# A change to a kernel

A Trainium2 kernel in raw Bass. Each change is traced through the code before it is run; then its result is given, and at the end why.

## The inputs

The reference program's inputs, by name, type and shape:

~~~text
L0_attn_x: float32 [8, 2048, 512]
L0_attn_Wq: float32 [512, 512]
L0_attn_Wk: float32 [512, 512]
L0_attn_Wv: float32 [512, 512]
L0_attn_Wo: float32 [512, 512]
L0_attn_Wg: float32 [512, 512]
L0_attn_Wb: float32 [512, 16]
L0_attn_cq_w: float32 [512, 4]
L0_attn_cq_b: float32 [512]
L0_attn_ck_w: float32 [512, 4]
L0_attn_ck_b: float32 [512]
L0_attn_cv_w: float32 [512, 4]
L0_attn_cv_b: float32 [512]
L0_attn_nw: float32 [32]
L0_ffn_weight: float32 [512, 512]
L0_ffn_bias: float32 [512]
~~~

## The kernel

This version passes the check below. Parts that the changes do not touch are left out, as marked.

~~~python
from contextlib import ExitStack
import concourse.bass as bass
from concourse import mybir
F32 = mybir.dt.float32
U32 = mybir.dt.uint32
ALU = mybir.AluOpType
ACT = mybir.ActivationFunctionType
AX_X = mybir.AxisListType.X
P = 128
D = 512
C = 32
H4 = P // C
Q4 = D // P
G = 256
NC = G // C
NT = G // P
# ... lines 17 to 22 stand in the diff
FP6_MAX = 7.5
EPS_MX = 1e-30
ROUND = 1.5 * 2.0 ** 20
class Signal:
    def __init__(self, sem, per, first_group=0):
        self.sem, self.per = sem, per
        self.credit = (SLACK + first_group) * per
    def after(self, group, n):
        k, c = group
        return k * (2 * self.per) + ((c + SLACK) * self.per + n)
def back(group, n):
    return (group[0], group[1] - n)
def parity(group):
    return group[1] % 2
def index(group):
    return group[0] * 2 + group[1]
def build(nc, x, Wq, Wk, Wv, Wo, Wg, Wb, cq_w, cq_b, ck_w, ck_b, cv_w, cv_b, nw, Wf, bias, out):
    groups = x.shape[0] * x.shape[1] // G
    with ExitStack() as ctx:
        def sb(name, shape, dt=F32):
            return ctx.enter_context(nc.sbuf_tensor(name, [P] + shape, dt))
        signals = []
        def signal(name, per, first_group=0):
            s = Signal(ctx.enter_context(nc.semaphore(name)), per, first_group)
            signals.append(s)
            return s
        def sem(name):
            return ctx.enter_context(nc.semaphore(name))
        w_proj = {n: sb("w_" + n, [Q4, D]) for n in "qkvg"}
        w_o = sb("w_o", [Q4, D])
        w_f = sb("w_f", [Q4, D])
        w_b = sb("w_b", [Q4, P])
        conv_w = sb("conv_w", [3, Q4, TAPS])
        conv_b = sb("conv_b", [3, Q4])
        nw_col = sb("nw_col", [1])
# ... lines 58 to 68 stand in the diff
        raw = [sb(f"raw{p}", [2, TAPS - 1 + G]) for p in range(2)]
        acc = [sb(f"acc{p}", [2, G]) for p in range(2)]
        hist = sb("hist", [BATCH, 3, Q4, TAPS - 1])
        kq = [sb(f"kq{p}", [2, Q4, G]) for p in range(2)]
# ... lines 73 to 79 left out
        neg_b = [sb(f"neg_b{p}", [Q4, NC]) for p in range(2)]
        ssq = sb("ssq", [Q4, NC])
        q_term = [sb(f"q_term{p}", [NC, Q4]) for p in range(2)]
        neg_b_gram = sb("neg_b_gram", [Q4 * NC, C])
        p_t = [sb(f"p_t{p}", [Q4, NC, C]) for p in range(2)]
        k_tok = [sb(f"k_tok{p}", [Q4, NC, C]) for p in range(2)]
        v_tok = sb("v_tok", [Q4, NC, C])
        a_v = [sb(f"a_v{p}", [Q4, NC, C]) for p in range(2)]
        inv = sb("inv", [C, C])
        outer = sb("outer", [16 * 16])
        inv_t = sb("inv_t", [Q4 * NC, C])
        state_all = sb("state_all", [BATCH, Q4, C])
        state = [sb(f"state{p}", [Q4, C]) for p in range(2)]
        z_scaled = sb("z_scaled", [Q4, C])
# ... lines 94 to 108 stand in the diff
        amax = sb("amax", [NT, D // C])
        scale_q = sb("scale_q", [NT, D // C])
        inv_scale = sb("inv_scale", [NT, D // C])
        x_d = sb("x_d", [NT, D])
        x_dt = sb("x_dt", [Q4, G])
        f_sb = sb("f_sb", [NT, D])
        norms = ["ln1", "lny", "ln2", "lnf"]
        bn = {n: sb("bn_" + n, [NT, 6]) for n in norms}
# ... lines 117 to 127 stand in the diff
        norm_made = {n: signal("norm_" + n, 6, f) for n, f in zip(norms, (0, -2, -2, -3))}
        rstd_made = {n: signal("rstd_" + n, 2, f) for n, f in zip(norms, (0, -2, -2, -3))}
        xt_full = signal("xt_full", 2)
# ... lines 131 to 137 stand in the diff
        o_full = signal("o_full", NC, -1)
        y_full = signal("y_full", 2, -2)
        dt_full = signal("dt_full", 2, -3)
        f_full = signal("f_full", 2, -3)
        xt_made = signal("xt_made", 2)
        tanh_made = signal("tanh_made", 1)
        raw_made = signal("raw_made", 6)
# ... lines 145 to 151 stand in the diff
        dt_made = signal("dt_made", 2, -3)
        hist_moved = signal("hist_moved", 12)
        conv_made = signal("conv_made", 36)
        scales_made = signal("scales_made", 8)
        gram_made = signal("gram_made", 8)
# ... lines 157 to 174 stand in the diff
        held = sem("held")
        weights_in = sem("weights_in")
        init_pool = sem("init_pool")
        init_dve = sem("init_dve")
        wq_chain = sem("wq_chain")
# ... lines 180 to 201 stand in the diff
            n = order.index(name)
            for b in range(4):
                names = order[:n] if b == 0 else order
# ... lines 205 to 209 left out
        ALL = ("front", "back", "tail", "last")
# ... lines 211 to 220 left out
        def last_front(group):
            return (0, min(group[1], groups - 1)) if isinstance(group[0], int) else group
# ... lines 223 to 234 left out
        def _(sp):
            for s in signals:
                if s.credit:
                    sp.sem_inc(s.sem, s.credit)
            sp.dma_start(x_in[:], rows(x_g, (0, 0))).then_inc(x_loaded.sem, 16)
# ... lines 240 to 246 stand in the diff
                sp.dma_start(conv_b[:, t], b.rearrange("(m p) -> p m", p=P), allow_slow_non_contiguous=True).then_inc(weights_in, 16)
            for h in range(H4):
                sp.dma_start(nw_col[C * h:C * h + C], nw.rearrange("(p o) -> p o", o=1)).then_inc(weights_in, 16)
# ... lines 250 to 255 left out
                sp.wait_ge(norm_made["ln1"].sem, norm_made["ln1"].after(i, 6))
# ... lines 257 to 282 left out
        def _(pe):
# ... lines 284 to 295 left out
            def open_bank(name, body, by_body):
                s, value = bank_before(name, body, by_body)
                pe.wait_ge(s.sem, value)
                return bank[bank_no[name]]
            def turn_x(g, n, body, by_body):
                b = open_bank(f"x{n}", body, by_body)
                pe.wait_ge(norm_made["ln1"].sem, norm_made["ln1"].after(g, 5 + n))
                for kc in range(Q4):
                    last = pe.transpose(b[:, P * kc:P * kc + P], x_n[:, n, P * kc:P * kc + P], ident[:])
                last.then_inc(xt_full.sem, 1)
            def project_beta(g, body, by_body):
# ... lines 307 to 338 stand in the diff
                        r = slice(C * h, C * h + C)
                        start = True if first is None else (first and q == 0)
                        last = pe.matmul(dst[r, C * q:C * q + C], lhs(r, q), rhs_of(r, q), start=start, stop=stop,
                                         skip_group_check=first is not None)
                return last
            def read_state(g, c):
                if c == 0:
                    pe.wait_ge(state_got.sem, state_got.after(g, 1))
                else:
# ... lines 348 to 369 stand in the diff
                    open_bank(f"y{n}", body, by_body)
                    pe.wait_ge(o_stat.sem, o_stat.after(g, 4))
                for kc in kcs:
                    last = pe.matmul(b[:], o_gated[:, kc, P * n:P * n + P], w_o[:, kc], start=(kc == 0), stop=(kc == Q4 - 1))
                if kcs[-1] == Q4 - 1:
                    last.then_inc(y_full.sem, 1)
            def turn_d(g, n, body, by_body):
                b = open_bank(f"d{n}", body, by_body)
                pe.wait_ge(quant_made.sem, quant_made.after(g, 10))
# ... lines 379 to 418 stand in the diff
            for half in range(2):
                for s in range(NT):
                    act.wait_ge(wt_full, NT * half + s + 1)
                    act.activation(w_f[:, :, P * (NT * half + s):P * (NT * half + s) + P],
                                   bank[s][:].rearrange("p (c o) -> p c o", c=Q4), ACT.Copy).then_inc(wt_moved, 1)
            act.wait_ge(init_dve, 1)
            act.wait_ge(init_pool, init_pool_steps)
# ... lines 426 to 434 stand in the diff
                act.wait_ge(scales_made.sem, scales_made.after(back(g, 1), 1))
                act.activation(beta_tanh[:], bank[bank_no["beta"]][:, 0:G], ACT.Tanh, scale=0.5).then_inc(tanh_made.sem, 1)
# ... lines 437 to 441 left out
            def first_tap(g, item):
                t, half = item // 2, item % 2
# ... lines 444 to 462 left out
            def square_of(g, t):
                act.wait_ge(silu_made.sem, silu_made.after(g, 2 * t + 2))
                if t == 0:
                    act.wait_ge(o_stat.sem, o_stat.after(back(g, 2), 1))
                else:
                    act.wait_ge(scales_made.sem, scales_made.after(g, 3))
                act.activation(square[:].rearrange("p q c t -> p q (c t)"), kq[parity(g)][:, t], ACT.Square).then_inc(square_made.sem, 1)
            def gate_silu(g, half):
                act.wait_ge(o_stat.sem, o_stat.after(back(g, 2), 4))
                act.wait_ge(gate_full.sem, gate_full.after(g, half + 1))
                act.activation(gate[parity(g)][:, 2 * half:2 * half + 2],
# ... lines 474 to 487 stand in the diff
                act.activation(y_sb[:, n], bank[bank_no[f"y{n}"]][:], ACT.Copy).then_inc(y_made.sem, 1)
# ... lines 489 to 544 stand in the diff
            dve.tensor_scalar(w_o[:], w_o[:], nw_col[:], None, ALU.mult)
            def per_block(view):
                return view[:, :, None].broadcast_to([P, view.shape[1], C])
            def quantise(src):
                blocks = "p s (b e) -> p (s b) e"
                flat = "p s b -> p (s b)"
                t, st = z_q[:].rearrange("p s n -> p (s n)"), step_q[:].rearrange("p s n -> p (s n)")
# ... lines 552 to 592 left out
            def norm_x_stats(g):
                for n in range(NT):
                    norm_stats("ln1", g, n, x_in, (x_loaded.sem, x_loaded.after(g, 16)))
            def norm_x(g):
                dve.wait_ge(xt_full.sem, xt_full.after(back(g, 1), 2))
                for n in range(NT):
                    normalise("ln1", g, n, x_n, x_in)
# ... lines 600 to 636 left out
            def query_term(g):
# ... lines 638 to 642 left out
                dve.tensor_scalar(q_term[parity(g)][:].rearrange("p c q -> p q c"), ssq[:], EPS_RMS * C,
                                  EPS_RMS * C * EPS_L2, ALU.mult, ALU.add).then_inc(s.sem, 1)
            def take_gram(g, q):
# ... lines 646 to 651 stand in the diff
                dve.tensor_tensor(p_t[parity(g)][:, q], b[:, :, 1], mask_incl[:, None, :].broadcast_to([P, NC, C]),
                                  ALU.mult).then_inc(gram_made.sem, 1)
            def turn_keys(g):
                dve.wait_ge(silu_made.sem, silu_made.after(g, 2))
                dve.wait_ge(s_full.sem, s_full.after(back(g, 2), NC))
                dve.transpose(k_tok[parity(g)][:].rearrange("p q c t -> p (q c t)"),
                              kq[parity(g)][:, 0].rearrange("p q t -> p (q t)")).then_inc(ktok_made.sem, 1)
# ... lines 659 to 668 stand in the diff
                n = C - 1 - j
                s = inv_step
# ... lines 671 to 679 left out
            def turn_inverse(g):
                dve.wait_ge(inv_step.sem, inv_step.after(g, 2 * (C - 2)))
                dve.wait_ge(u_full.sem, u_full.after(back(g, 1), NC))
                dve.transpose(inv_t[:].rearrange("p u i -> p i u"), inv[:]).then_inc(invt_made.sem, 1)
            def get_state(g):
                dve.wait_ge(state_put.sem, state_put.after(back(g, 1), 1))
                dve.tensor_scalar(state[0][:], state_all[:, slot(g)].rearrange("p o q v -> p (o q) v"), 1.0, None, ALU.mult).then_inc(state_got.sem, 1)
            def put_state(g):
                dve.wait_ge(state_made.sem, state_made.after(g, NC))
                dve.tensor_scalar(state_all[:, slot(g)].rearrange("p o q v -> p (o q) v"), state[0][:], 1.0, None, ALU.mult).then_inc(state_put.sem, 1)
            def make_rhs(g, c):
# ... lines 691 to 697 stand in the diff
                dve.wait_ge(s.sem, s.after(g, 2 * c + 1))
                dve.wait_ge(u_made.sem, u_made.after(g, c))
# ... lines 700 to 706 stand in the diff
                    dve.wait_ge(state_got.sem, state_got.after(g, 1))
# ... lines 708 to 714 stand in the diff
                dve.wait_ge(osq_made.sem, osq_made.after(g, 1))
                dve.tensor_reduce(o_mean[:].rearrange("p c q -> p (c q)"), square[:].rearrange("p a b v -> p (a b) v"),
                                  AX_X, ALU.add).then_inc(s.sem, 1)
                dve.wait_ge(s.sem, s.after(g, 1))
                dve.wait_ge(o_norm.sem, o_norm.after(back(g, 1), 1))
                dve.scalar_tensor_tensor(o_var[:], o_mean[:], 1.0 / C, q_term[parity(g)][:], ALU.mult, ALU.add)\
                   .then_inc(s.sem, 1)
            def turn_o(g):
# ... lines 723 to 729 stand in the diff
                dve.wait_ge(gate_made.sem, gate_made.after(g, 2))
                dve.wait_ge(y_full.sem, y_full.after(back(g, 1), 2))
                dve.tensor_tensor(o_gated[:], o_ch.rearrange("p q c t -> p q (c t)"), gate[parity(g)][:], ALU.mult)\
                   .then_inc(s.sem, 1)
            def norm_y_stats(g, n):
# ... lines 735 to 741 stand in the diff
                for n in part:
                    if n == 4:
                        dve.wait_ge(o_stat.sem, o_stat.after(g, 4))
                    if n == 0:
                        dve.wait_ge(norm_made["ln2"].sem, norm_made["ln2"].after(g, 6))
# ... lines 747 to 751 left out
            def add_bias(g, n):
                dve.wait_ge(stored.sem, stored.after(back(g, 1), 16))
                dve.wait_ge(f_full.sem, f_full.after(g, n + 1))
                dve.tensor_tensor(f_sb[:, n], bank[bank_no[f"f{n}"]][:], bias_row[:], ALU.add).then_inc(f_made.sem, 1)
                norm_stats("lnf", g, n, f_sb, (f_made.sem, f_made.after(g, n + 1)))
            norm_x_stats((0, 0))
            norm_x((0, 0))
# ... lines 759 to 847 stand in the diff
                s = rstd_made[name]
                pool.wait_ge(norm_made[name].sem, norm_made[name].after(g, 4))
# ... lines 850 to 853 left out
            def key_norms(g):
# ... lines 855 to 860 left out
            def blocks_times(dst, src, scale):
                return pool.tensor_tensor(dst.rearrange("p a b e -> p (a b) e"), src.rearrange("p a b e -> p (a b) e"),
                                          scale.rearrange("p a b -> p (a b)")[:, :, None].broadcast_to([P, Q4 * NC, C]), ALU.mult)
            def scale_values(g):
                s = kscale_made
                pool.wait_ge(s.sem, s.after(g, 2))
# ... lines 867 to 876 stand in the diff
                pool.tensor_tensor(o_rstd[:].rearrange("p c q -> p (c q)"), o_var[:].rearrange("p c q -> p (c q)"),
# ... lines 878 to 915 stand in the diff
        'L0_ffn_bias']
# ... lines 917 to 932 left out
~~~

## The check

Each version is built for the chip and then run in the instruction-level simulator with its race detector on. The run must end, and the outputs must be finite and agree with the reference within bounds. A version can fail by a data race, a semaphore race, a deadlock, NaN or inf, wrong values, a read of memory that it has not written, or a refusal by the build. The simulator fills memory that was never written with NaN and refuses most reads of bytes that still belong to an earlier tile.

## Change 1, to the kernel above

~~~diff
--- before.py
+++ after.py
@@ -17,6 +17,7 @@
 TAPS = 4
 BATCH = 8
 SLACK = 6
+BANKS = 5
 EPS_LN = 1e-5
 EPS_L2 = 1e-6
 EPS_RMS = 1e-5
@@ -58,11 +59,11 @@
         bias_row = sb("bias_row", [D])
         ident = sb("ident", [P])
         mask_incl = sb("mask_incl", [C])
-        mask_strict = sb("mask_strict", [C])
+        mask_rows = sb("mask_rows", [C])
         minus_half = sb("minus_half", [Q4 * NC])
         x_in = sb("x_in", [NT, D])
         x_n = sb("x_n", [NT, D])
-        x_t = [sb(f"x_t{p}", [Q4, G]) for p in range(2)]
+        x_t = sb("x_t", [Q4, G])
         beta_tanh = sb("beta_tanh", [G])
         beta_tok = sb("beta_tok", [NC, C])
         beta = sb("beta", [Q4, NC])
@@ -94,15 +95,15 @@
         rhs = sb("rhs", [Q4, C])
         u_sb = sb("u_sb", [Q4, C])
         gate = [sb(f"gate{p}", [Q4, G]) for p in range(2)]
-        o_tok = sb("o_tok", [NC, Q4, C])
+        o_tok = [sb(f"o_tok{p}", [NC, Q4, C]) for p in range(2)]
         o_mean = sb("o_mean", [NC, Q4])
         o_var = sb("o_var", [NC, Q4])
         o_rstd = sb("o_rstd", [NC, Q4])
-        o_scaled = sb("o_scaled", [NC, Q4, C])
+        o_scaled = v_tok[:].rearrange("p q c v -> p (q c v)").rearrange("p (c q v) -> p c q v", c=NC, q=Q4)
         o_gated = sb("o_gated", [Q4, G])
         x_res = sb("x_res", [NT, D])
         y_sb = sb("y_sb", [NT, D])
-        x_1 = sb("x_1", [NT, D])
+        x_1 = [sb(f"x_1{p}", [NT, D]) for p in range(2)]
         z_q = sb("z_q", [NT, D])
         step_q = sb("step_q", [NT, D])
         o_ch = step_q[:].rearrange("p s n -> p (s n)").rearrange("p (q c t) -> p q c t", q=Q4, c=NC)
@@ -117,11 +118,9 @@
         mv = {n: sb("mv_" + n, [NT, 2]) for n in norms}
         ve = {n: sb("ve_" + n, [NT]) for n in norms}
         rstd = {n: sb("rstd_" + n, [NT]) for n in norms}
-        bank = [ctx.enter_context(nc.psum_tensor(f"bank{b}", [P, D], F32)) for b in range(4)]
-        z_ps = ctx.enter_context(nc.psum_tensor("z_ps", [P, D], F32))
-        u_ps = ctx.enter_context(nc.psum_tensor("u_ps", [P, D], F32))
-        s_ps = ctx.enter_context(nc.psum_tensor("s_ps", [P, D], F32))
-        o_ps = ctx.enter_context(nc.psum_tensor("o_ps", [P, D], F32))
+        bank = [ctx.enter_context(nc.psum_tensor(f"bank{b}", [P, D], F32)) for b in range(BANKS)]
+        chain_ps = ctx.enter_context(nc.psum_tensor("chain_ps", [P, D], F32))
+        o_ps = [ctx.enter_context(nc.psum_tensor(f"o_ps{p}", [P, D], F32)) for p in range(2)]
         x_loaded = signal("x_loaded", 16)
         res_loaded = signal("res_loaded", 16)
         stored = signal("stored", 16)
@@ -131,7 +130,7 @@
         beta_full = signal("beta_full", 1)
         proj_full = signal("proj_full", 6)
         gram_full = signal("gram_full", 4)
-        gate_full = signal("gate_full", 2, -1)
+        gate_full = signal("gate_full", 2)
         z_full = signal("z_full", NC, -1)
         u_full = signal("u_full", NC, -1)
         s_full = signal("s_full", NC, -1)
@@ -145,7 +144,7 @@
         tap_made = signal("tap_made", 12)
         silu_made = signal("silu_made", 6)
         square_made = signal("square_made", 2)
-        gate_made = signal("gate_made", 2, -1)
+        gate_made = signal("gate_made", 2)
         o_made = signal("o_made", NC, -1)
         osq_made = signal("osq_made", 1, -2)
         y_made = signal("y_made", 2, -2)
@@ -157,18 +156,18 @@
         ktok_made = signal("ktok_made", 1)
         vtok_made = signal("vtok_made", 1)
         inv_begun = signal("inv_begun", 1)
-        inv_step = signal("inv_step", 2 * (C - 2), -1)
-        invt_made = signal("invt_made", 1, -1)
+        inv_step = signal("inv_step", 2 * (C - 2))
+        invt_made = signal("invt_made", 1)
         state_got = signal("state_got", 1, -1)
         state_put = signal("state_put", 1, -1)
         rhs_made = signal("rhs_made", 2 * NC, -1)
         u_made = signal("u_made", NC, -1)
         state_made = signal("state_made", NC, -1)
         o_stat = signal("o_stat", 4, -2)
-        quant_made = signal("quant_made", 10, -2)
+        quant_made = signal("quant_made", 10, -3)
         f_made = signal("f_made", 2, -3)
         kscale_made = signal("kscale_made", 3)
-        invt_masked = signal("invt_masked", 1, -1)
+        gram_masked = signal("gram_masked", Q4)
         o_norm = signal("o_norm", 2, -2)
         x1_made = signal("x1_made", 2, -2)
         out_made = signal("out_made", 2, -3)
@@ -180,22 +179,29 @@
         wt_full = sem("wt_full")
         wt_moved = sem("wt_moved")
         prepared = sem("prepared")
-        order = ["x0", "x1", "beta", "d0", "d1", "k0", "k1", "q0", "f0", "q1", "f1", "g0", "y0",
-                 "v0", "g1", "y1", "v1", "gram0", "gram1", "gram2", "gram3"]
-        bank_no = {name: n % 4 for n, name in enumerate(order)}
+        plan = ("x0 x1", "beta k0.0", "k0.1",
+                "k1.0 k1.1", "q0.0", "q0.1 d0 d1",
+                "q1.0", "q1.1 y0.0", "y0.1 y1.0",
+                "y1.1 v0.0", "v0.1", "gram0",
+                "gram1", "gram2", "gram3",
+                "v1.0", "v1.1 f0.0", "f0.1",
+                "f1.0", "f1.1 g0.0", "g0.1",
+                "g1.0", "g1.1", "")
+        order = list(dict.fromkeys(item.split(".")[0] for slot_items in plan for item in slot_items.split()))
+        bank_no = {name: n % BANKS for n, name in enumerate(order)}
         emptied = {"beta": (tanh_made, 0, 1)}
         for n in range(2):
             emptied[f"x{n}"] = (xt_made, 0, n + 1)
             emptied[f"d{n}"] = (dt_made, 3, n + 1)
             emptied[f"f{n}"] = (f_made, 3, n + 1)
             emptied[f"y{n}"] = (y_made, 2, n + 1)
-            emptied[f"g{n}"] = (gate_made, 1, n + 1)
+            emptied[f"g{n}"] = (gate_made, 0, n + 1)
             for t, name in enumerate("kqv"):
                 emptied[f"{name}{n}"] = (tap_made, 0, 2 * (2 * t + n) + 2)
         for n in range(4):
             emptied[f"gram{n}"] = (gram_made, 0, 2 * n + 2)
         stage_of = {"x": "front", "b": "front", "k": "front", "q": "front", "v": "front",
-                    "d": "last", "f": "last", "y": "tail", "g": "back"}
+                    "d": "last", "f": "last", "y": "tail", "g": "front"}
         def stage(name):
             return "front" if name.startswith("gram") else stage_of[name[0]]
         def bank_before(name, body, stages_by_body):
@@ -240,7 +246,7 @@
             for name, w in zip("qkvg", (Wq, Wk, Wv, Wg)):
                 sp.dma_start(w_proj[name][:], w.rearrange("(c p) n -> p c n", p=P)).then_inc(weights_in, 16)
             sp.dma_start(w_o[:], Wo.rearrange("(c p) n -> p c n", p=P)).then_inc(weights_in, 16)
-            sp.dma_start(x_t[0][:, :, :].rearrange("p a b -> p (a b)")[:, 0:Q4 * 16].rearrange("p (c h) -> p c h", c=Q4),
+            sp.dma_start(x_t[:].rearrange("p a b -> p (a b)")[:, 0:Q4 * 16].rearrange("p (c h) -> p c h", c=Q4),
                          Wb.rearrange("(c p) h -> p c h", p=P)).then_inc(weights_in, 16)
             for t, (w, b) in enumerate(((ck_w, ck_b), (cq_w, cq_b), (cv_w, cv_b))):
                 sp.dma_start(conv_w[:, t], w.rearrange("(m p) j -> p m j", p=P)).then_inc(weights_in, 16)
@@ -307,32 +313,28 @@
                 b = open_bank("beta", body, by_body)
                 pe.wait_ge(xt_made.sem, xt_made.after(g, 2))
                 for kc in range(Q4):
-                    last = pe.matmul(b[:, 0:G], w_b[:, kc], x_t[parity(g)][:, kc], start=(kc == 0), stop=(kc == Q4 - 1))
+                    last = pe.matmul(b[:, 0:G], w_b[:, kc], x_t[:, kc], start=(kc == 0), stop=(kc == Q4 - 1))
                 last.then_inc(beta_full.sem, 1)
             def project(name, half, part, g, body, by_body, full):
                 b = bank[bank_no[f"{name}{half}"]]
                 if part == 0:
                     open_bank(f"{name}{half}", body, by_body)
-                todo = [(m, kc) for m in range(2) for kc in range(Q4)]
-                for m, kc in todo[3 * part:3 * part + 3]:
-                    col = P * (2 * half + m)
-                    last = pe.matmul(b[:, G * m:G * m + G], w_proj[name][:, kc, col:col + P], x_t[parity(g)][:, kc],
+                col = P * (2 * half + part)
+                for kc in range(Q4):
+                    last = pe.matmul(b[:, G * part:G * part + G], w_proj[name][:, kc, col:col + P], x_t[:, kc],
                                      start=(kc == 0), stop=(kc == Q4 - 1))
-                if part == 2:
+                if part == 1:
                     last.then_inc(full.sem, 1)
-            def gram(q, cs, g, body, by_body):
-                b = bank[bank_no[f"gram{q}"]].rearrange("p (c a i) -> p c a i", c=NC, a=2)
-                if cs[0] == 0:
-                    open_bank(f"gram{q}", body, by_body)
-                    pe.wait_ge(silu_made.sem, silu_made.after(g, 4))
-                    pe.sem_inc(held, 1)
-                for c in cs:
+            def gram(q, g, body, by_body):
+                b = open_bank(f"gram{q}", body, by_body)[:].rearrange("p (c a i) -> p c a i", c=NC, a=2)
+                pe.wait_ge(silu_made.sem, silu_made.after(g, 4))
+                pe.sem_inc(held, 1)
+                for c in range(NC):
                     for h in range(H4):
                         r = slice(C * h, C * h + C)
                         last = pe.matmul(b[r, c], kq[parity(g)][r, 0, q, C * c:C * c + C],
                                          kq[parity(g)][r, :, q, C * c:C * c + C], start=True, stop=True)
-                if cs[-1] == NC - 1:
-                    last.then_inc(gram_full.sem, 1)
+                last.then_inc(gram_full.sem, 1)
             def tiles(dst, lhs, rhs_of, first=None, stop=True):
                 for q in range(Q4):
                     for h in range(H4):
@@ -348,22 +350,22 @@
                     pe.wait_ge(state_made.sem, state_made.after(g, c))
                 pe.sem_inc(held, 1)
                 key, st = kq[parity(g)], state[c % 2]
-                tiles(z_ps, lambda r, q: key[r, 0, q, C * c:C * c + C], lambda r, q: st[r, q]).then_inc(z_full.sem, 1)
-                pe.wait_ge(o_made.sem, o_made.after(g, c))
+                tiles(chain_ps, lambda r, q: key[r, 0, q, C * c:C * c + C], lambda r, q: st[r, q]).then_inc(z_full.sem, 1)
+                pe.wait_ge(o_made.sem, o_made.after(g, c - 1))
                 pe.sem_inc(held, 1)
-                tiles(o_ps, lambda r, q: key[r, 1, q, C * c:C * c + C], lambda r, q: st[r, q], first=True, stop=False)
+                tiles(o_ps[c % 2], lambda r, q: key[r, 1, q, C * c:C * c + C], lambda r, q: st[r, q], first=True, stop=False)
             def solve(g, c):
                 if c == 0:
-                    pe.wait_ge(invt_masked.sem, invt_masked.after(g, 1))
+                    pe.wait_ge(invt_made.sem, invt_made.after(g, 1))
                 pe.wait_ge(rhs_made.sem, rhs_made.after(g, 2 * c + 2))
                 pe.sem_inc(held, 1)
-                tiles(u_ps, lambda r, q: inv_t[r, q * NC + c], lambda r, q: rhs[r, q]).then_inc(u_full.sem, 1)
+                tiles(chain_ps, lambda r, q: inv_t[r, q * NC + c], lambda r, q: rhs[r, q]).then_inc(u_full.sem, 1)
             def update(g, c):
                 pe.wait_ge(u_made.sem, u_made.after(g, c + 1))
                 pe.sem_inc(held, 1)
                 p = parity(g)
-                tiles(s_ps, lambda r, q: k_tok[p][r, q, c], lambda r, q: u_sb[r, q]).then_inc(s_full.sem, 1)
-                tiles(o_ps, lambda r, q: p_t[p][r, q, c], lambda r, q: u_sb[r, q], first=False).then_inc(o_full.sem, 1)
+                tiles(chain_ps, lambda r, q: k_tok[p][r, q, c], lambda r, q: u_sb[r, q]).then_inc(s_full.sem, 1)
+                tiles(o_ps[c % 2], lambda r, q: p_t[p][r, q, c], lambda r, q: u_sb[r, q], first=False).then_inc(o_full.sem, 1)
             def project_out(g, n, kcs, body, by_body):
                 b = bank[bank_no[f"y{n}"]]
                 if kcs[0] == 0:
@@ -379,40 +381,41 @@
                 for kc in range(Q4):
                     last = pe.transpose(b[:, P * kc:P * kc + P], x_d[:, n, P * kc:P * kc + P], ident[:])
                 last.then_inc(dt_full.sem, 1)
-            def linear(g, n, body, by_body):
-                b = open_bank(f"f{n}", body, by_body)
-                pe.wait_ge(dt_made.sem, dt_made.after(g, n + 1))
-                for kc in range(Q4):
+            def linear(g, n, kcs, body, by_body):
+                b = bank[bank_no[f"f{n}"]]
+                if kcs[0] == 0:
+                    open_bank(f"f{n}", body, by_body)
+                    pe.wait_ge(dt_made.sem, dt_made.after(g, n + 1))
+                for kc in kcs:
                     last = pe.matmul(b[:], x_dt[:, kc, P * n:P * n + P], w_f[:, kc], start=(kc == 0), stop=(kc == Q4 - 1))
-                last.then_inc(f_full.sem, 1)
+                if kcs[-1] == Q4 - 1:
+                    last.then_inc(f_full.sem, 1)
             def body(i, stages, by_body):
                 g0, g1, g2, g3 = (back(i, n) for n in range(4))
-                front, rec, tail, end = (s in stages for s in ALL)
-                if front:
-                    turn_x(g0, 0, i, by_body)
-                    turn_x(g0, 1, i, by_body)
-                    project_beta(g0, i, by_body)
-                if end:
-                    turn_d(g3, 0, i, by_body)
-                    turn_d(g3, 1, i, by_body)
-                for name in order[5:17]:
-                    kind, half = name[0], int(name[1])
-                    if kind == "f" and end:
-                        linear(g3, half, i, by_body)
-                    elif kind == "y" and tail:
-                        project_out(g2, half, range(Q4), i, by_body)
-                    elif kind == "g" and rec:
-                        for part in range(3):
-                            project("g", half, part, g1, i, by_body, gate_full)
-                    elif kind in "kqv" and front:
-                        for part in range(3):
-                            project(kind, half, part, g0, i, by_body, proj_full)
                 for c in range(NC):
-                    for part, step in enumerate((read_state, solve, update)):
-                        if rec:
+                    for n, step in enumerate((read_state, solve, update)):
+                        if "back" in stages:
                             step(g1, c)
-                        if c < 4 and front:
-                            gram(c, ((0, 1, 2), (3, 4, 5), (6, 7))[part], g0, i, by_body)
+                        for item in plan[3 * c + n].split():
+                            name, _, part = item.partition(".")
+                            if stage(name) not in stages:
+                                continue
+                            kcs = range(2 * int(part), 2 * int(part) + 2) if part else None
+                            if name == "beta":
+                                project_beta(g0, i, by_body)
+                            elif name.startswith("gram"):
+                                gram(int(name[-1]), g0, i, by_body)
+                            elif name[0] == "x":
+                                turn_x(g0, int(name[1]), i, by_body)
+                            elif name[0] == "d":
+                                turn_d(g3, int(name[1]), i, by_body)
+                            elif name[0] == "f":
+                                linear(g3, int(name[1]), kcs, i, by_body)
+                            elif name[0] == "y":
+                                project_out(g2, int(name[1]), kcs, i, by_body)
+                            else:
+                                project(name[0], int(name[1]), int(part), g0, i, by_body,
+                                        gate_full if name[0] == "g" else proj_full)
             bodies(pe, body)
         @block.scalar
         def _(act):
@@ -426,9 +429,9 @@
             act.wait_ge(prepared, 1)
             act.wait_ge(weights_in, 16 * (n_weight_dmas + 1))
             def move_x(g, n):
-                act.wait_ge(gate_full.sem, gate_full.after(back(g, 2), 2))
+                act.wait_ge(gate_full.sem, gate_full.after(back(g, 1), 2))
                 act.wait_ge(xt_full.sem, xt_full.after(g, n + 1))
-                act.activation(x_t[parity(g)][:, :, P * n:P * n + P],
+                act.activation(x_t[:, :, P * n:P * n + P],
                                bank[bank_no[f"x{n}"]][:].rearrange("p (c t) -> p c t", c=Q4), ACT.Copy).then_inc(xt_made.sem, 1)
             def beta_half_tanh(g):
                 act.wait_ge(beta_full.sem, beta_full.after(g, 1))
@@ -474,14 +477,14 @@
                                bank[bank_no[f"g{half}"]][:].rearrange("p (m t) -> p m t", m=2), ACT.Silu).then_inc(gate_made.sem, 1)
             def move_o(g, c):
                 if c == 0:
-                    act.wait_ge(o_norm.sem, o_norm.after(back(g, 1), 2))
+                    act.wait_ge(o_norm.sem, o_norm.after(back(g, 2), 2))
                 act.wait_ge(o_full.sem, o_full.after(g, c + 1))
-                act.activation(o_tok[:, c], o_ps[:, 0:P].rearrange("p (q v) -> p q v", q=Q4), ACT.Copy).then_inc(o_made.sem, 1)
+                act.activation(o_tok[parity(g)][:, c], o_ps[c % 2][:, 0:P].rearrange("p (q v) -> p q v", q=Q4), ACT.Copy).then_inc(o_made.sem, 1)
             def square_o(g):
                 act.wait_ge(o_made.sem, o_made.after(g, NC))
                 act.wait_ge(scales_made.sem, scales_made.after(last_front(back(g, -1)), 7))
                 act.activation(square[:].rearrange("p a b v -> p (a b v)"),
-                               o_tok[:].rearrange("p c q v -> p (c q v)"), ACT.Square).then_inc(osq_made.sem, 1)
+                               o_tok[parity(g)][:].rearrange("p c q v -> p (c q v)"), ACT.Square).then_inc(osq_made.sem, 1)
             def move_y(g, n):
                 act.wait_ge(x1_made.sem, x1_made.after(back(g, 1), n + 1))
                 act.wait_ge(y_full.sem, y_full.after(g, n + 1))
@@ -489,56 +492,65 @@
             def body(i, stages, by_body):
                 g0, g1, g2, g3 = (back(i, n) for n in range(4))
                 front, rec, tail, end = (s in stages for s in ALL)
+                def move_os(cs):
+                    if rec:
+                        for c in cs:
+                            move_o(g1, c)
+                if front:
+                    move_x(g0, 0)
+                    move_x(g0, 1)
                 if tail:
                     square_o(g2)
                 if front:
-                    move_x(g0, 0)
-                    move_x(g0, 1)
                     beta_half_tanh(g0)
+                    first_tap(g0, 0)
+                    first_tap(g0, 1)
+                    silu(g0, 0)
                 if end:
                     move_d(g3, 0)
                     move_d(g3, 1)
                 if front:
-                    first_tap(g0, 0)
-                    first_tap(g0, 1)
-                    silu(g0, 0)
                     first_tap(g0, 2)
                     silu(g0, 1)
                     square_of(g0, 0)
+                move_os(range(0, 2))
+                if front:
                     first_tap(g0, 3)
                     silu(g0, 2)
-                if rec:
-                    gate_silu(g1, 0)
                 if tail:
                     move_y(g2, 0)
                 if front:
-                    first_tap(g0, 4)
                     silu(g0, 3)
-                if rec:
-                    gate_silu(g1, 1)
                 if tail:
                     move_y(g2, 1)
-                if front:
+                move_os(range(2, 3))
+                if front:
+                    first_tap(g0, 4)
+                    square_of(g0, 1)
+                move_os(range(3, 4))
+                if front:
+                    silu(g0, 4)
                     first_tap(g0, 5)
-                    silu(g0, 4)
+                move_os(range(4, 6))
+                if front:
                     silu(g0, 5)
-                for c in range(NC):
-                    if c == 1 and front:
-                        square_of(g0, 1)
-                    if rec:
-                        move_o(g1, c)
+                    gate_silu(g0, 0)
+                move_os(range(6, 7))
+                if front:
+                    gate_silu(g0, 1)
+                move_os(range(7, 8))
             bodies(act, body)
         @block.vector
         def _(dve):
-            for t in (x_t[1], inv, k_tok[1], p_t[1], kq[1], a_v[1], neg_b[1], state_all, hist, o_tok, gate[0],
-                      x_res, x_1, w_b):
+            for t in (inv_t, k_tok[1], p_t[1], kq[1], a_v[1], neg_b[1], state_all, hist, o_tok[0], o_tok[1], gate[0], gate[1],
+                      x_res, x_1[0], x_1[1], z_q, w_b):
                 dve.memset(t[:], 0.0)
             dve.memset(q_term[0][:], 1.0)
             dve.memset(q_term[1][:], 1.0)
             dve.drain().then_inc(init_dve, 1)
             dve.wait_ge(init_dve, 1)
             dve.wait_ge(weights_in, 16 * n_weight_dmas)
-            wb_in = x_t[0][:].rearrange("p a b -> p (a b)")[:, 0:Q4 * 16].rearrange("p (c q h) -> p c h q", c=Q4, q=Q4)
+            wb_in = x_t[:].rearrange("p a b -> p (a b)")[:, 0:Q4 * 16].rearrange("p (c q h) -> p c h q", c=Q4, q=Q4)
             wb_out = w_b[:].rearrange("p c (h r) -> p c h r", h=H4)
             for kc in range(Q4):
                 dve.tensor_copy(wb_out[:, kc, :, 0:Q4], wb_in[:, kc])
@@ -646,6 +658,7 @@
                 b = bank[bank_no[f"gram{q}"]][:].rearrange("p (c a i) -> p c a i", c=NC, a=2)
                 dve.wait_ge(gram_full.sem, gram_full.after(g, q + 1))
                 dve.wait_ge(scales_made.sem, scales_made.after(g, 6))
+                dve.wait_ge(inv_begun.sem, inv_begun.after(back(g, 1), 1))
                 dve.tensor_tensor(neg_b_gram[:, NC * q:NC * q + NC], b[:, :, 0], per_block(neg_b[parity(g)][:, q]),
                                   ALU.mult).then_inc(gram_made.sem, 1)
                 dve.wait_ge(o_full.sem, o_full.after(back(g, 2), NC))
@@ -659,10 +672,12 @@
             def turn_values(g):
                 dve.wait_ge(silu_made.sem, silu_made.after(g, 6))
                 dve.wait_ge(kscale_made.sem, kscale_made.after(back(g, 1), 3))
+                dve.wait_ge(o_stat.sem, o_stat.after(back(g, 2), 3))
                 dve.transpose(v_tok[:].rearrange("p q c t -> p (q c t)"),
                               v_ch[:].rearrange("p q t -> p (q t)")).then_inc(vtok_made.sem, 1)
             def begin_inverse(g):
-                dve.wait_ge(gram_made.sem, gram_made.after(g, 8))
+                dve.wait_ge(gram_masked.sem, gram_masked.after(g, Q4))
+                dve.wait_ge(invt_made.sem, invt_made.after(back(g, 1), 1))
                 dve.transpose(inv[:].rearrange("p i j -> p j i"),
                               neg_b_gram[:].rearrange("p u j -> p j u")).then_inc(inv_begun.sem, 1)
             def eliminate(g, j):
@@ -691,7 +706,7 @@
                 p, s = parity(g), rhs_made
                 dve.wait_ge(z_full.sem, z_full.after(g, c + 1))
                 dve.wait_ge(s.sem, s.after(g, 2 * c))
-                dve.tensor_tensor(z_scaled[:], z_ps[:, 0:P].rearrange("p (q v) -> p q v", q=Q4), per_block(neg_b[p][:, :, c]),
+                dve.tensor_tensor(z_scaled[:], chain_ps[:, 0:P].rearrange("p (q v) -> p q v", q=Q4), per_block(neg_b[p][:, :, c]),
                                   ALU.mult).then_inc(s.sem, 1)
                 if c == 0:
                     dve.wait_ge(kscale_made.sem, kscale_made.after(g, 3))
@@ -700,7 +715,7 @@
                 dve.tensor_tensor(rhs[:], a_v[p][:, :, c], z_scaled[:], ALU.add).then_inc(s.sem, 1)
             def make_u(g, c):
                 dve.wait_ge(u_full.sem, u_full.after(g, c + 1))
-                dve.tensor_tensor(u_sb[:], u_ps[:, 0:P].rearrange("p (q v) -> p q v", q=Q4), rhs[:], ALU.add)\
+                dve.tensor_tensor(u_sb[:], chain_ps[:, 0:P].rearrange("p (q v) -> p q v", q=Q4), rhs[:], ALU.add)\
                    .then_inc(u_made.sem, 1)
             def make_state(g, c):
                 if c == 0:
@@ -708,7 +723,7 @@
                 else:
                     dve.wait_ge(state_made.sem, state_made.after(g, c))
                 dve.wait_ge(s_full.sem, s_full.after(g, c + 1))
-                dve.tensor_tensor(state[(c + 1) % 2][:], s_ps[:, 0:P].rearrange("p (q v) -> p q v", q=Q4), state[c % 2][:],
+                dve.tensor_tensor(state[(c + 1) % 2][:], chain_ps[:, 0:P].rearrange("p (q v) -> p q v", q=Q4), state[c % 2][:],
                                   ALU.add).then_inc(state_made.sem, 1)
             def o_variance(g):
                 s = o_stat
@@ -723,7 +738,7 @@
                 s = o_stat
                 dve.wait_ge(o_norm.sem, o_norm.after(g, 2))
                 dve.wait_ge(quant_made.sem, quant_made.after(back(g, 1), 9))
-                dve.transpose(o_ch.rearrange("p q c t -> p c q t"), o_scaled[:]).then_inc(s.sem, 1)
+                dve.transpose(o_ch.rearrange("p q c t -> p c q t"), o_scaled).then_inc(s.sem, 1)
             def gate_o(g):
                 s = o_stat
                 dve.wait_ge(s.sem, s.after(g, 3))
@@ -735,7 +750,7 @@
                 norm_stats("lny", g, n, y_sb, (y_made.sem, y_made.after(g, n + 1)))
             def norm_x1_stats(g):
                 for n in range(NT):
-                    norm_stats("ln2", g, n, x_1, (x1_made.sem, x1_made.after(g, n + 1)))
+                    norm_stats("ln2", g, n, x_1[parity(g)], (x1_made.sem, x1_made.after(g, n + 1)))
             def quantise_part(g, part):
                 s = quant_made
                 steps = quantise(z_q)
@@ -759,89 +774,89 @@
             def body(i, stages, by_body):
                 g0, g1, g2, g3 = (back(i, n) for n in range(4))
                 front, rec, tail, end = (s in stages for s in ALL)
-                elim = (range(1, 6), range(6, 11), range(11, 16), range(16, 21), range(21, 26), range(26, C - 1))
-                if tail:
-                    o_variance(g2)
-                if front:
-                    make_beta(g0)
-                for n in range(6):
-                    if rec:
-                        for j in elim[n]:
-                            eliminate(g1, j)
-                    if front:
-                        convolve(g0, n)
-                    if n == 1 and tail:
+                def front_part(n):
+                    if n == 4:
+                        make_beta(g0)
+                        norm_x_stats(back(g0, -1))
+                    if n in (5, 7, 8, 9):
+                        convolve(g0, {5: 0, 7: 1, 8: 2, 9: 3}[n])
+                    if n == 9:
+                        turn_keys(g0)
+                    if n == 10:
+                        key_scales(g0)
+                    if n in (11, 12, 13, 14):
+                        take_gram(g0, n - 11)
+                    if n == 12:
+                        query_term(g0)
+                    if n == 14:
+                        convolve(g0, 4)
+                    if n == 15:
+                        begin_inverse(g0)
+                    if n == 17:
+                        convolve(g0, 5)
+                    if n == 19:
+                        turn_values(g0)
+                    if n == 20:
+                        norm_x(back(g0, -1))
+                    eliminated = {15: 1, 16: 4, 17: 6, 18: 10, 19: 12, 20: 15, 21: 20, 22: 26, 23: C - 1}
+                    if n in eliminated:
+                        for j in range(eliminated.get(n - 1, 1), eliminated[n]):
+                            eliminate(g0, j)
+                def tail_part(n):
+                    if n == 3:
+                        o_variance(g2)
+                    if n == 6:
                         turn_o(g2)
                         gate_o(g2)
-                    if n in (2, 3) and end:
-                        add_bias(g3, n - 2)
-                if rec:
-                    turn_inverse(g1)
-                    get_state(g1)
-                if end:
-                    normalise("lnf", g3, 0, f_sb, f_sb)
-                    normalise("lnf", g3, 1, f_sb, f_sb)
-                for c in range(NC):
-                    if rec:
-                        make_rhs(g1, c)
-                    if c == 0 and front:
-                        key_scales(g0)
-                    if c == 1 and tail:
-                        norm_y_stats(g2, 0)
-                        norm_y_stats(g2, 1)
-                    if c == 4 and tail:
-                        norm_x1_stats(g2)
-                    if c == 5 and tail:
-                        quantise_part(g2, range(0, 4))
-                    if c == 6 and tail:
-                        quantise_part(g2, range(6, 8))
-                    if c == 7 and tail:
-                        quantise_part(g2, range(9, 10))
-                    if rec:
-                        make_u(g1, c)
-                    if c == 0 and front:
-                        turn_values(g0)
-                    if c == 2 and tail:
+                    if n in (10, 11):
+                        norm_y_stats(g2, n - 10)
+                    if n == 13:
                         normalise("lny", g2, 0, y_sb, y_sb)
                         normalise("lny", g2, 1, y_sb, y_sb)
-                    if 1 <= c < 5 and front:
-                        take_gram(g0, c - 1)
-                    if c == 5 and tail:
-                        quantise_part(g2, range(4, 6))
-                    if c == 6 and tail:
-                        quantise_part(g2, range(8, 9))
-                    if c == 7 and front:
-                        begin_inverse(g0)
-                    if rec:
-                        make_state(g1, c)
-                    if c == 1 and front:
-                        query_term(g0)
-                    if c == 3 and front:
-                        turn_keys(g0)
-                    if c == 4 and tail:
-                        normalise("ln2", g2, 0, z_q, x_1)
-                        normalise("ln2", g2, 1, z_q, x_1)
-                    if c == 5 and front:
-                        norm_x_stats(back(g0, -1))
-                    if c == 6 and front:
-                        norm_x(back(g0, -1))
+                    if n == 16:
+                        norm_x1_stats(g2)
+                    if n == 18:
+                        normalise("ln2", g2, 0, z_q, x_1[parity(g2)])
+                        normalise("ln2", g2, 1, z_q, x_1[parity(g2)])
+                def last_part(n):
+                    if n < 4:
+                        quantise_part(g3, (range(0, 4), range(4, 7), range(7, 9), range(9, 10))[n])
+                    if n in (18, 20):
+                        add_bias(g3, (n - 18) // 2)
+                    if n == 22:
+                        normalise("lnf", g3, 0, f_sb, f_sb)
+                        normalise("lnf", g3, 1, f_sb, f_sb)
+                if rec:
+                    get_state(g1)
+                for c in range(NC):
+                    for n, step in enumerate((make_rhs, make_u, make_state)):
+                        if rec:
+                            step(g1, c)
+                        if end:
+                            last_part(3 * c + n)
+                        if tail:
+                            tail_part(3 * c + n)
+                        if front:
+                            front_part(3 * c + n)
                 if rec:
                     put_state(g1)
+                if front:
+                    turn_inverse(g0)
             bodies(dve, body)
         @block.gpsimd
         def _(pool):
             for t, value in ((ident, 0.0), (mask_incl, 1.0), (minus_half, -0.5)):
                 pool.memset(t[:], value).then_inc(init_pool, 1)
-            pool.memset(mask_strict[:], 1.0).then_inc(init_pool, 1)
+            pool.memset(mask_rows[:], 1.0).then_inc(init_pool, 1)
             pool.wait_ge(init_pool, 4)
             pool.affine_select(out=ident[:], in_=ident[:], compare_op=ALU.not_equal, fill=1.0, base=0,
                                pattern=[[-1, P]], channel_multiplier=1).then_inc(init_pool, 1)
-            for mask, base in ((mask_incl, 0), (mask_strict, -1)):
+            for mask, base, sign in ((mask_incl, 0, 1), (mask_rows, -1, -1)):
                 for h in range(H4):
                     r = slice(C * h, C * h + C)
-                    pool.wait_ge(init_pool, 5 + h + (H4 if mask is mask_strict else 0))
+                    pool.wait_ge(init_pool, 5 + h + (H4 if mask is mask_rows else 0))
                     pool.affine_select(out=mask[r], in_=mask[r], compare_op=ALU.is_ge, fill=0.0, base=base,
-                                       pattern=[[1, C]], channel_multiplier=-1).then_inc(init_pool, 1)
+                                       pattern=[[sign, C]], channel_multiplier=-sign).then_inc(init_pool, 1)
             pool.wait_ge(init_pool, init_pool_steps)
             pool.wait_ge(init_dve, 1)
             def make_rstd(name, g):
@@ -867,10 +882,10 @@
                 pool.wait_ge(vtok_made.sem, vtok_made.after(g, 1))
                 pool.wait_ge(rhs_made.sem, rhs_made.after(back(g, 2), 2 * NC))
                 blocks_times(a_v[parity(g)][:], v_tok[:], a_scale[:]).then_inc(s.sem, 1)
-            def mask_inverse(g):
-                pool.wait_ge(invt_made.sem, invt_made.after(g, 1))
-                pool.tensor_tensor(inv_t[:], inv_t[:], mask_strict[:, None, :].broadcast_to([P, Q4 * NC, C]), ALU.mult)\
-                    .then_inc(invt_masked.sem, 1)
+            def mask_gram(g, q):
+                pool.wait_ge(gram_made.sem, gram_made.after(g, 2 * q + 1))
+                m = neg_b_gram[:, NC * q:NC * q + NC]
+                pool.tensor_tensor(m, m, mask_rows[:, None, :].broadcast_to([P, NC, C]), ALU.mult).then_inc(gram_masked.sem, 1)
             def scale_o(g):
                 s = o_norm
                 pool.wait_ge(o_stat.sem, o_stat.after(g, 2))
@@ -878,38 +893,42 @@
                                    minus_half[:], ALU.pow).then_inc(s.sem, 1)
                 pool.wait_ge(s.sem, s.after(g, 1))
                 pool.wait_ge(o_stat.sem, o_stat.after(back(g, 1), 3))
-                blocks_times(o_scaled[:], o_tok[:], o_rstd[:]).then_inc(s.sem, 1)
+                pool.wait_ge(kscale_made.sem, kscale_made.after(last_front(back(g, -1)), 3))
+                blocks_times(o_scaled, o_tok[parity(g)][:], o_rstd[:]).then_inc(s.sem, 1)
             def add_residual(g):
                 pool.wait_ge(res_loaded.sem, res_loaded.after(g, 16))
-                pool.wait_ge(norm_made["ln2"].sem, norm_made["ln2"].after(back(g, 1), 6))
+                pool.wait_ge(out_made.sem, out_made.after(back(g, 2), 2))
                 for n in range(NT):
                     pool.wait_ge(norm_made["lny"].sem, norm_made["lny"].after(g, 5 + n))
-                    pool.tensor_tensor(x_1[:, n], y_sb[:, n], x_res[:, n], ALU.add).then_inc(x1_made.sem, 1)
+                    pool.tensor_tensor(x_1[parity(g)][:, n], y_sb[:, n], x_res[:, n], ALU.add).then_inc(x1_made.sem, 1)
             def add_x1(g):
                 for n in range(NT):
                     pool.wait_ge(norm_made["lnf"].sem, norm_made["lnf"].after(g, 5 + n))
-                    pool.tensor_tensor(f_sb[:, n], f_sb[:, n], x_1[:, n], ALU.add).then_inc(out_made.sem, 1)
+                    pool.tensor_tensor(f_sb[:, n], f_sb[:, n], x_1[parity(g)][:, n], ALU.add).then_inc(out_made.sem, 1)
             make_rstd("ln1", (0, 0))
             def body(i, stages, by_body):
                 g0, g1, g2, g3 = (back(i, n) for n in range(4))
                 front, rec, tail, end = (s in stages for s in ALL)
                 if tail:
                     scale_o(g2)
+                if front:
+                    key_norms(g0)
+                    mask_gram(g0, 0)
+                    mask_gram(g0, 1)
+                if tail:
+                    make_rstd("lny", g2)
+                if front:
+                    mask_gram(g0, 2)
+                    mask_gram(g0, 3)
+                if tail:
+                    add_residual(g2)
+                    make_rstd("ln2", g2)
+                if front:
+                    make_rstd("ln1", back(g0, -1))
+                    scale_values(g0)
                 if end:
                     make_rstd("lnf", g3)
-                if rec:
-                    mask_inverse(g1)
-                if end:
                     add_x1(g3)
-                if front:
-                    key_norms(g0)
-                    scale_values(g0)
-                if tail:
-                    make_rstd("lny", g2)
-                    add_residual(g2)
-                    make_rstd("ln2", g2)
-                if front:
-                    make_rstd("ln1", back(g0, -1))
             bodies(pool, body)
 _INS = ['L0_attn_x', 'L0_attn_Wq', 'L0_attn_Wk', 'L0_attn_Wv', 'L0_attn_Wo', 'L0_attn_Wg', 'L0_attn_Wb', 'L0_attn_cq_w',
         'L0_attn_cq_b', 'L0_attn_ck_w', 'L0_attn_ck_b', 'L0_attn_cv_w', 'L0_attn_cv_b', 'L0_attn_nw', 'L0_ffn_weight',
~~~

### Trace

1. The hunks in order.
 - BANKS = 5.
 - mask_rows replaces mask_strict; x_t becomes single.
 - o_tok and x_1 are doubled; o_scaled aliases v_tok.
 - PSUM becomes 5 bank tiles, chain_ps and two o_ps.
 - gate_full, gate_made, inv_step and invt_made move to first group 0; quant_made moves to -3; gram_masked replaces invt_masked.
 - plan and order are new; g moves to the front stage.
 - The Wb staging DMA goes to x_t.
 - PE: project has two parts, gram takes one step, the chain uses chain_ps and o_ps[c % 2], and the body follows plan.
 - ACT: move_x waits on back(g, 1), move_o uses parities, and the body interleaves `move_os`.
 - DVE: memset list, take_gram, turn_values and begin_inverse waits, a slot-based body.
 - Pool: mask_rows, mask_gram, scale_o, add_residual, add_x1, new body order.

2. PSUM size: 5 + 1 + 2 = 8 tiles of [P, 512] fp32, 2 KiB each. The Trainium skill's PSUM page gives 8 banks of 2 KiB per partition, so they fit exactly. Order is x0 x1 beta k0 k1 q0 d0 d1 q1 y0 y1 v0 gram0-3 v1 f0 f1 g0 g1, 21 names. Banks: x0 0, k1 4, q0 0, d0 1, y0 4, gram3 0, g1 0. First appearance in plan is also opening order on PE.

3. Does chain_ps get overwritten while read? z(c) is read by make_rhs, and solve waits rhs_made 2c+2. u is read by make_u, and update waits u_made c+1. s is read by make_state, and read_state(c+1) waits state_made c+1. At c = 0, state_got follows state_put, which follows state_made NC. Every reuse is covered.

4. Is o_ps reused safely? `pe.wait_ge(o_made.sem, o_made.after(g, c - 1))`: c=0 requires seven moves of the previous group, whose c=6 used o_ps[0]; c=1 requires eight; c=2 requires move_o(0) of this group; c=7 requires six moves. As data ordering this is right. It also makes PE depend on ACT within a body, taken up in step 8.

5. Masking: base -1, pattern +(-1) per column and channel_multiplier +1 keep p > col, so neg_b_gram[i, u, j] keeps i > j. The transposed inverse was formerly masked col > p, the same triangle. outer is 16*16, which suits products of n rows by j columns, but the elimination lines are left out. mask_gram waits gram_made 2q+1; begin_inverse waits gram_masked 4 and invt_made of the previous group; take_gram waits inv_begun of the previous group. inv_t is rewritten after u_full(g-1, 8). Elimination covers 1..30 (3+2+4+2+3+5+6+5 = 30 steps), matching 2*(C-2) increments.

6. v_tok as o_scaled: scale_o(g2) waits kscale_made(g1, 3), so the values were read. turn_values(g0) waits o_stat(g2, 3), so turn_o has finished. o_tok is reused after o_norm(g3, 2), and x_1 after out_made two groups back. For group -2 that last value is (-4+6)*2+2 = 6, equal to the credit (6-3)*2 = 6. z_q, inv_t, both gates, both o_tok and both x_1 are memset for the negative groups. x_t is refilled only after gate_full of the previous group, its last reader.

7. Pool order: add_residual(g2) now precedes add_x1(g3). Could SP issue the residual load only after storing g3? The SP lines are left out, so this stays undecided.

8. Can the engines finish one body with front and back both in stages? Slots are 3c + n.
 - PE slot 6 is read_state(g1, 2): it waits state_made 2, issues z(2), then waits o_made.after(g1, 1). Credit is (6-1)*8 = 40; for g1 = (0, -1) the target is 5*8+1 = 41. Nothing but move_o(g1, 0) supplies it.
 - ACT order is move_x, square_o, beta_half_tanh, first_tap 0 and 1, silu 0, move_d, first_tap 2, `silu(g0, 1)`, `square_of(g0, 0)`, and only then `move_os(range(0, 2))`. square_of(g0, 0) itself waits silu_made.after(g0, 2), two finished silus.
 - silu(g0, 1) takes item 1, the second half of k. conv_made has 36 increments, six for each of six items, and first_tap supplies only the first of TAPS = 4 taps. The silu wait line is left out, but the activation of item 1 requires DVE's remaining taps, convolve(g0, 1).
 - DVE: `if n in (5, 7, 8, 9): convolve(g0, {5: 0, 7: 1, 8: 2, 9: 3}[n])`. Item 1 is at slot 7, c=2, n=1. The loop runs `step(g1, c)` first, here make_u(g1, 2), which waits u_full.after(g1, 3).
 - u_full 3 comes from solve(g1, 2), PE slot 7, behind the o_made wait of slot 6.

9. Does a different order break the circle? ACT and DVE queues are strict FIFO in the TensorE page of the Trainium skill, so move_o(0) cannot pass silu(1), nor can convolve 1 pass make_u(2). PE pulls only weight loads ahead; its matmuls stay in program order, and solve(2) also sits behind an explicit wait. The cycle is: PE waits for move_o(0), ACT for convolve 1, DVE for u(2), PE for itself. The older version put all six convolutions before the chain and had no such loop.

10. Do later places repeat it? PE slot 9 needs moves 0 and 1, the same ACT position. Slot 12 needs move_o(2), behind silu 3, from convolve 3 at DVE slot 9, earlier than slot 12. Slot 15 needs move_o(3) behind square_of 1, whose scales come at DVE slot 10. Slot 18 needs move_o(4), behind silu 4 from slot 14 and tap 5 from PE slot 16. Slot 21 needs move_o(5), in the same ACT batch. These close. Only the batch before slots 6 and 9 is placed too late.

11. Weighing: buffer reuse, masks and credits hold where printed. The cycle at slot 6 does not depend on timing and is met in the first body with both stages. Its one unseen link is silu's wait on the convolution, which the data flow requires. The SP order is a possible second hang of the same kind. The forecast is that the run will stop with PE on o_made, ACT on the convolution of item 1 and DVE on u_full.

Verdict before the run: it deadlocks (chance of passing: 9 in 100).

### Result

The version deadlocked.

~~~text
DeadlockException: Deadlock detected!
simulate(): machine quiescent with 8 timeline(s) still parked — deadlock:
  Core 0: PE waits for ACT, ACT waits for DVE, DVE waits for PE.
  The program has branches, so an instruction said to be still to come may never run.
  Core 0: PE is stuck at I-603 (EventSemaphore, just before kernel.py:343): o_made (Sem130) is 40 and must be >= 41. ACT I-3328 (Activation, kernel.py:482) would add 1, but comes 4 instructions after I-3318, where ACT is stuck; 23 more instructions would add to it.
  Core 0: ACT is stuck at I-3318 (Activation, kernel.py:465): conv_made (Sem135) is 222 and must be >= 228. DVE I-3911 (TensorScalarPtr, kernel.py:628) adds 1 on each pass of its loop, and DVE is stuck in that loop at I-3955; 71 more instructions would add to it.
  Core 0: DVE is stuck at I-3955 (TensorTensor, kernel.py:718): u_full (Sem117) is 42 and must be >= 43. PE I-392 (Matmult, kernel.py:343) adds 1 on each pass of its loop, and PE is stuck in that loop at I-603; 23 more instructions would add to it.
  Core 0: SP is stuck at I-133 (DMACopy, kernel.py:263): norm_ln1 (Sem103) is 46 and must be >= 48. DVE I-3867 (BNStats, kernel.py:593) adds 1 on each pass of its loop, and DVE is stuck in that loop at I-3955; 11 more instructions would add to it.
  Core 0: PL is stuck at I-5882 (TensorTensor, kernel.py:872): scales_made (Sem136) is 50 and must be >= 52. DVE I-3850 (StreamTranspose, kernel.py:633) adds 1 on each pass
~~~

## Trying a fix

Step 8 found this circle. PE's o_made 40 against 41 lacks move_o(g1, 0); ACT's conv_made 222 against 228 is item 1's convolution; DVE's u_full 42 against 43 is make_u(g1, 2). Moving the first move_os batch before silu(g0, 1) supplies the missing move.

~~~diff
--- before.py
+++ after.py
@@ -510,9 +510,9 @@
                     move_d(g3, 0)
                     move_d(g3, 1)
+                move_os(range(0, 2))
                 if front:
                     first_tap(g0, 2)
                     silu(g0, 1)
                     square_of(g0, 0)
-                move_os(range(0, 2))
                 if front:
                     first_tap(g0, 3)
~~~

Moves 0 and 1 need only updates in PE slots 2 and 5, while silu 0 and move_d need DVE slots 5 and 3 and PE slot 5. All lie before PE's o_made wait in slot 6, so the circle opens. Counts and space stay the same, and later batches close. The unseen SP residual and store order, against Pool's new order, remains the main risk. Chance of passing: 76 in 100.

The patched version passed the check.

The run confirms that the circle is gone and that no second fault follows in the check; the patched version was not run on a chip. The patch cures the fault. It gives up no part of the change, and `first_tap(g0, 2)` needs PE slot 5 anyway. The forecast's "need only updates" is false: move 0 also has `act.wait_ge(o_norm.sem, o_norm.after(back(g, 2), 2))`, which an earlier body supplies.

## Why change 1 failed

The rule comes from the code: an engine cannot pass its own wait, so each thing queued ahead of an evacuation must be able to finish before the work that needs the evacuated buffer. The Trainium skill's TensorE page adds that ACT and DVE are strict FIFO and PE's matmuls stay in order. A chip would hang too (not run).

In the kernel before change 1 all six convolutions stood before DVE's chain loop, so ACT could reach `move_o`.

The trace in hindsight. The forecast before the first run was right, and by the real cause. Step 8 decided it.

Step 8 rested on silu's left-out wait line; the message's wait on conv_made confirms it. Step 10's claim that the later batches close was by reading. The failing version stopped before those slots. The patched version leaves every later batch where it was and runs to the end, which bears the claim out.

Step 7's doubt about SP's order rested on left-out lines. The patched version leaves SP and Pool alone and passes the check, so no such hang arises there. SP and Pool in the message wait on DVE and are victims.

To carry over. When independent work is interleaved with a cross-engine chain that reuses buffers, take each reuse of a buffer and check that everything queued ahead of its evacuation can finish without anything that comes after that reuse on any engine.
